# A change to a kernel

A Trainium2 kernel in Tile for eight cores. Each change is traced through the code before it is run; then its result is given, and at the end why.

## The inputs

From the reference program:

~~~python
kernel_name = 'mk_macaron_d2_jaxref_r8_6a3c23'
~~~

The reference program's inputs, by name, type and shape, before any split over the cores:

~~~text
L0_attn_hidden_states: bfloat16 [1, 1024, 512]
L0_attn_Wq: bfloat16 [512, 4096]
L0_attn_bq: bfloat16 [4096]
L0_attn_Wk: bfloat16 [512, 4096]
L0_attn_bk: bfloat16 [4096]
L0_attn_Wv: bfloat16 [512, 4096]
L0_attn_bv: bfloat16 [4096]
L0_attn_Wo: bfloat16 [4096, 512]
L0_attn_bo: bfloat16 [512]
L0_attn_gq: bfloat16 [4096]
L0_attn_gk: bfloat16 [4096]
L0_ffn_w12: bfloat16 [1024, 512]
L0_ffn_b12: bfloat16 [1024]
L0_ffn_w3: bfloat16 [512, 512]
L0_ffn_b3: bfloat16 [512]
L1_attn_Wq: bfloat16 [4096, 512]
L1_attn_bq: bfloat16 [4096]
L1_attn_Wk: bfloat16 [1024, 512]
L1_attn_bk: bfloat16 [1024]
L1_attn_Wv: bfloat16 [1024, 512]
L1_attn_bv: bfloat16 [1024]
L1_attn_Wo: bfloat16 [512, 4096]
L1_attn_M: bfloat16 [8, 128, 128]
L1_attn_z: bfloat16 [8, 128]
L1_ffn_w_gate: bfloat16 [1376, 512]
L1_ffn_w_up: bfloat16 [1376, 512]
L1_ffn_w_down: bfloat16 [512, 1376]
~~~

## The kernel

This version passes the check below.

~~~python
from contextlib import ExitStack
import concourse.bass as bass
from concourse import mybir
from concourse.masks import make_identity
BF = mybir.dt.bfloat16
F32 = mybir.dt.float32
I8 = mybir.dt.int8
AF = mybir.ActivationFunctionType
OP = mybir.AluOpType
AX = mybir.AxisListType
GROUPS = [list(range(8))]
NUDGE = 1.0 + 2.0**-22
HALF = 0.5 - 2.0**-16
SCALE = 128.0**-0.5
EPS_HI, EPS_LO = 9.98377799987793e-07, 1.622538547962904e-09
PARTS = ((0, 256, 2), (256, 416, 2), (416, 512, 4))
GOOD = 128 * 32 * 8
def input_shard_spec():
    c = ("core_a", "core_b", "hbm")
    return {
        "L0_attn_hidden_states": (None, c, None),
        "L0_attn_Wq": (None, c),
        "L0_attn_Wk": (None, c),
        "L0_attn_Wv": (None, c),
        "L0_attn_bq": (c,),
        "L0_attn_bk": (c,),
        "L0_attn_bv": (c,),
        "L0_attn_gq": (c,),
        "L0_attn_gk": (c,),
        "L0_attn_Wo": (c, None),
        "L1_attn_Wo": (None, c),
        "L1_attn_M": (c, None, None),
    }
class X:
    def __init__(self, halves):
        self.h = halves
class K:
    def __init__(self, tc, ins, outs, pools):
        self.tc, self.nc, self.ins, self.outs = tc, tc.nc, ins, outs
        self.const, self.work, self.ps = pools
        self.n = 0
    def one(self, shape, dt=BF, name=None, tag=None, bufs=1):
        self.n += 1
        name = name or f"c{self.n}"
        return self.const.tile(shape, dt, name=name, tag=tag or name, bufs=bufs)
    def stage(self, shape, name):
        return self.const.tile(shape, BF, name=name, tag="stage", bufs=1)
    def xr(self, dt=F32):
        return self.const.tile([128, 512], dt, name="xr", tag="xr", bufs=2)
    def psb(self, shape=(128, 512), dt=F32):
        return self.ps.tile(list(shape), dt, name="pb", tag="pb", bufs=4)
    def psa(self, shape=(128, 1024), dt=F32):
        return self.ps.tile(list(shape), dt, name="pa", tag="pa", bufs=2)
    def banks(self):
        t = self.psa((128, 2, 512))
        return X([t[:, 0, 0:256], t[:, 1, 0:256]])
    def wide(self):
        return X([self.psa()[:, 0:256] for hf in range(2)])
    def settle(self, x, after=None):
        st = self.stats()
        xs = self.xr()
        for hf in range(2):
            self.bn(st, hf, x.h[hf])
        if after:
            after(st[0:1, 1, 0:1])
        for hf in range(2):
            self.nc.scalar.copy(xs[:, hf * 256:hf * 256 + 256], x.h[hf])
        return xs[:], st
    def chain(self, *seq):
        info = mybir.DependencyInfo(mybir.DependencyClass.NoSync, mybir.DependencyReason.DATA)
        for a, b in zip(seq, seq[1:]):
            self.tc.add_manual_dep(b.ins, a.ins.name, info, reason="engine order")
    def evac(self, eng, out, in_):
        if eng == "h":
            self.nc.scalar.mul(out, in_, 0.5)
        elif eng == "v":
            self.nc.vector.tensor_copy(out, in_)
        else:
            self.nc.scalar.copy(out, in_)
    def load(self):
        nc, ins = self.nc, self.ins
        self.mhalf = self.one([128, 1], F32, "mhalf")
        nc.vector.memset(self.mhalf[:], -0.5)
        self.x0 = self.one([128, 512], BF, "x0")
        nc.sync.dma_start(self.x0[:], ins["L0_attn_hidden_states"][0])
        self.w12T = self.one([128, 4, 1024], BF, "w12T")
        self.w3T = self.one([128, 4, 512], BF, "w3T")
        for c in (slice(0, 512), slice(512, 1024)):
            nc.sync.dma_start_transpose(self.w12T[:, :, c], ins["L0_ffn_w12"][c])
        for k in (0, 2):
            nc.sync.dma_start_transpose(self.w3T[:, k:k + 2], ins["L0_ffn_w3"][:, k * 128:k * 128 + 256])
        self.ident = self.one([128, 128], BF, "ident")
        make_identity(nc, self.ident[:])
        self.dummy = self.one([128, 1], F32, "dummy")
        nc.scalar.activation(self.dummy[:], self.mhalf[:], AF.Silu)
        self.ones = self.one([128, 512], BF, "ones")
        nc.vector.memset(self.ones[:], 1.0)
        self.b12 = self.one([128, 1024], BF, "b12r")
        nc.vector.memset(self.b12[:], 0.0)
        nc.scalar.dma_start(self.b12[0:1, :], ins["L0_ffn_b12"][:].unsqueeze(0))
        self.b12h = self.one([128, 128], BF, "b12h")
        nc.gpsimd.memset(self.b12h[:], 0.0)
        self.bq1 = self.one([128, 128], BF, "bq1r")
        nc.vector.memset(self.bq1[:], 0.0)
        self.b3 = self.one([128, 512], BF, "b3b")
        nc.vector.memset(self.b3[:], 0.0)
        nc.scalar.dma_start(self.b3[0:1, :], ins["L0_ffn_b3"][:].unsqueeze(0))
        self.bo = self.one([128, 512], BF, "bob")
        nc.vector.memset(self.bo[:], 0.0)
        self.rh = []
        for i in range(4):
            t = self.one([128, 128], BF, f"rh{i}")
            nc.vector.memset(t[:], 0.0)
            self.rh.append(t)
        self.eps = self.one([128, 8], BF, "eps")
        nc.gpsimd.memset(self.eps[:], 0.0)
        nc.gpsimd.memset(self.eps[0:1, :], EPS_HI)
        nc.gpsimd.memset(self.eps[32:33, :], EPS_LO)
        self.half = self.one([128, 128], BF, "half")
        nc.gpsimd.memset(self.half[:], 0.5)
        self.W = {}
        self.wqkv = self.one([128, 3, 4, 512], BF, "wqkv", "wqkv")
        self.wload(0, "Wq")
        rows = self.one([28, 128], BF, "rows")
        r = 0
        self.col = {}
        for nm, key, cnt in (("bq", "L0_attn_bq", 4), ("bk", "L0_attn_bk", 4),
                             ("bv", "L0_attn_bv", 4), ("gq", "L0_attn_gq", 4), ("gk", "L0_attn_gk", 4)):
            nc.sync.dma_start(rows[r:r + cnt], ins[key].rearrange("(h d) -> h d", d=128))
            self.col[nm] = r
            r += cnt
        nc.sync.dma_start(rows[r:r + 8], ins["L1_attn_z"][:, :])
        self.col["z"] = r
        self.rows = rows
    def wload(self, i, nm):
        self.nc.sync.dma_start(self.wqkv[:, i], self.ins["L0_attn_" + nm].rearrange("(k p) n -> p k n", p=128))
        self.W[nm] = self.wqkv[:, i]
    def gate(self, ap):
        self.nc.gpsimd.tensor_copy(ap, self.xg[0:1, 1, 0, 0, 0:1])
    def load_late(self):
        nc, ins = self.nc, self.ins
        self.gate(self.wqkv[0:1, 1, 0, 0:1])
        self.wload(1, "Wk")
        self.gate(self.wqkv[0:1, 2, 0, 0:1])
        self.wload(2, "Wv")
        self.gate(self.bo[0:1, 0:1])
        nc.sync.dma_start(self.bo[0:1], ins["L0_attn_bo"][:].unsqueeze(0))
        self.gate(self.b12h[0:1, 0:1])
        nc.sync.dma_start(self.b12h[0:8], ins["L0_ffn_b12"].rearrange("(h d) -> h d", d=128))
        self.gate(self.bq1[0:1, 0:1])
        nc.sync.dma_start(self.bq1[0:8], ins["L1_attn_bq"].rearrange("(h g d) -> h g d", g=4, d=128)[:, 0])
        t = self.one([128, 4, 512], BF, "Wo")
        self.gate(t[0:1, 0, 0:1])
        nc.sync.dma_start(t[:], ins["L0_attn_Wo"].rearrange("(h d) n -> d h n", d=128))
        self.W["Wo"] = t
    def load_turned(self):
        nc, ins = self.nc, self.ins
        turn = nc.sync.dma_start_transpose
        self.m1T = self.one([128, 128], BF, "m1T")
        turn(self.m1T[:].unsqueeze(1), ins["L1_attn_M"][0])
        self.wo1T = self.stage([128, 4, 512], "wo1T")
        turn(self.wo1T[:], ins["L1_attn_Wo"][:, :])
        self.wq1T = self.one([128, 4, 1024], BF, "wq1T")
        for h in range(8):
            turn(self.wq1T[:, :, h * 128:(h + 1) * 128], ins["L1_attn_Wq"][h * 512:h * 512 + 128])
        self.gT = self.one([128, 4, 1376], BF, "gT")
        turn(self.gT[:], ins["L1_ffn_w_gate"][:, :])
    def load_turned2(self):
        nc, ins = self.nc, self.ins
        turn = nc.sync.dma_start_transpose
        self.uT = self.one([128, 4, 1376], BF, "uT")
        nc.gpsimd.tensor_copy(self.uT[0:1, 0, 0:1], self.L[0:1, 0, 7:8])
        turn(self.uT[:], ins["L1_ffn_w_up"][:, :])
        self.dT = self.one([128, 11, 512], BF, "dT")
        nc.gpsimd.tensor_copy(self.dT[0:1, 0, 0:1], self.L[0:1, 1, 3:4])
        turn(self.dT[:, 0:10], ins["L1_ffn_w_down"][:, 0:1280])
        turn(self.dT[:, 10:11], ins["L1_ffn_w_down"][:, 1248:1376])
        nc.gpsimd.memset(self.dT[0:32, 10], 0.0)
    def consts(self):
        nc = self.nc
        nc.vector.tensor_tensor(self.E[:], self.ident[:, 0:8].unsqueeze(2).to_broadcast([128, 8, 128]),
                                self.ident[:, 8:16].unsqueeze(2).to_broadcast([128, 8, 128]), op=OP.add)
    def prep_cols(self):
        nc = self.nc
        p = self.psb([128, 28], BF)
        nc.tensor.transpose(p[:], self.rows[:], self.ident[0:28, 0:28])
        self.cols = self.one([128, 28], F32, "cols")
        nc.vector.tensor_copy(self.cols[:], p[:])
        z = self.col["z"]
        self.zT = self.one([128, 8], BF, "zT")
        nc.vector.tensor_copy(self.zT[:], self.cols[:, z:z + 8])
        g = self.one([128, 4], F32, "gqk")
        a, b = self.col["gq"], self.col["gk"]
        nc.vector.tensor_mul(g[:], self.cols[:, a:a + 4], self.cols[:, b:b + 4])
        self.gqk = self.one([128, 4], F32, "gqks")
        nc.vector.tensor_scalar(self.gqk[:], g[:], SCALE * 4096.0, None, op0=OP.mult)
    def warm(self):
        nc = self.nc
        p = self.psa()
        for i in range(9):
            nc.tensor.matmul(p[:, 0:512], lhsT=self.ones[:, 0:128], rhs=self.ones[:], start=True, stop=True)
    def pre0(self, xt):
        self.E = self.one([128, 8, 128], BF, "E")
        self.nc.gpsimd.tensor_copy(self.E[0:1, 0, 0:1], xt[0:1, 2, 0:1])
        self.xg = self.one([128, 2, 8, 2, 128], BF, "xg", "A")
        self.nc.gpsimd.tensor_copy(self.xg[0:1, 0, 0, 0, 0:1], xt[0:1, 2, 0:1])
    def fill(self, p, n):
        for i in range(n):
            self.nc.tensor.matmul(p[:], lhsT=self.ident[:], rhs=self.w12T[:, 0, 0:512], start=True, stop=True)
    def fill_after(self, dep, n):
        p = self.psb()
        self.nc.scalar.copy(p[0:1, 0:1], dep)
        self.fill(p, n)
    def prep_mw(self):
        nc = self.nc
        w = self.wo1T
        nc.gpsimd.tensor_tensor(w[:, 0:2], w[:, 0:2], w[:, 2:4], op=OP.add)
        nc.gpsimd.tensor_tensor(w[:, 0], w[:, 0], w[:, 1], op=OP.add)
        p = self.psb()
        nc.tensor.matmul(p[:], lhsT=self.m1T[:], rhs=w[:, 0], start=True, stop=True)
        self.mw = self.one([128, 512], BF, "mw")
        nc.vector.tensor_copy(self.mw[:], p[:])
    def exchange(self, out_t, in_t, **kw):
        with self.tc.collective(replica_groups=GROUPS, shared_outs=[out_t], sems=1) as cc:
            (s,) = cc.sems
            inc = cc.remote_dma_broadcast_einops(out_t, in_t, remote_sem=s, **kw)
            cc.wait_inc(s, inc, acquire=[out_t])
    def gather(self, xt):
        nc = self.nc
        with self.tc.collective(replica_groups=GROUPS, shared_outs=[self.xg[:]], sems=2) as cc:
            incs = [cc.remote_dma_broadcast_einops(self.xg[:, hf], xt[:, hf * 2:hf * 2 + 2], remote_sem=cc.sems[hf],
                                                   repeat="R p k t -> S p R k t") for hf in range(2)]
            for hf in range(2):
                cc.wait_inc(cc.sems[hf], incs[hf], acquire=[self.xg[:, hf]])
    def stats(self):
        return self.work.tile([128, 2, 6], F32, name="bst")
    def bn(self, st, hf, x):
        self.nc.vector.bn_stats(st[:, hf], x)
        if hf == 0:
            self.nc.gpsimd.tensor_scalar(st[:, 0, 2:3], st[:, 0, 2:3], 512 * 1e-5, None, op0=OP.add)
    def ln_T(self, x, st, evac="vv"):
        nc = self.nc
        mv = self.work.tile([128, 2], F32, name="bmv")
        nc.vector.bn_aggr(mv[:], st[:])
        rs = self.work.tile([128, 1], F32, name="brs")
        nc.gpsimd.tensor_tensor(rs[:], mv[:, 1:2], self.mhalf[:], op=OP.pow)
        xh = self.work.tile([128, 512], BF, name="xh")
        xt = self.work.tile([128, 4, 128], BF, name="xt")
        for hf in range(2):
            c = slice(hf * 256, hf * 256 + 256)
            nc.vector.tensor_scalar(xh[:, c], x[:, c], mv[:, 0:1], rs[:, 0:1], op0=OP.subtract, op1=OP.mult)
            p = self.psb([128, 256], BF)
            for k in range(2):
                nc.tensor.transpose(p[:, k * 128:(k + 1) * 128], xh[:, hf * 256 + k * 128:hf * 256 + (k + 1) * 128], self.ident[:])
            self.evac(evac[hf], xt[:, hf * 2:hf * 2 + 2].rearrange("p k t -> p (k t)"), p[:])
        return xt
    def split(self, x, dep, name):
        nc = self.nc
        if name == "x1":
            t = self.one([128, 2, 512], BF, name)
        else:
            t = self.work.tile([128, 2, 512], BF, name=name, tag="sqr", bufs=6)
        nc.scalar.copy(t[:, 0], x)
        nc.gpsimd.tensor_copy(t[0:1, 1, 0:1], dep)
        nc.vector.tensor_tensor(t[:, 1], x, t[:, 0], op=OP.subtract)
        return [t[:, 0], t[:, 1]]
    def resid(self, x, res, bias=None, mul=None):
        for hf in range(2):
            c = slice(hf * 256, hf * 256 + 256)
            for i, t in enumerate(res):
                self.nc.tensor.matmul(x.h[hf], lhsT=self.ident[:], rhs=t[:, c], start=(i == 0), stop=False)
            if bias is not None:
                self.nc.tensor.matmul(x.h[hf], lhsT=mul[:], rhs=bias[:, c], start=False, stop=False)
    def ffn0(self, x, st, out, res=None, pre=None, hook=None):
        nc = self.nc
        xt = self.ln_T(x, st, "sv" if pre else "vv")
        if pre:
            pre(xt)
        if res is None:
            res = self.split(x, xt[0:1, 2, 0:1], "x2")
        halves = (slice(0, 256), slice(256, 512))
        ab = [[self.psb()[:, 0:256] for hf in range(2)] for b in range(2)]
        order = ((0, 0), (0, 1), (1, 0), (1, 1)) if pre else ((0, 0), (1, 0), (0, 1), (1, 1))
        sg = self.work.tile([128, 512], F32, name="sg0", tag="sg1")
        x4 = self.work.tile([128, 4, 128], BF, name="x4")
        for n, (b, hf) in enumerate(order):
            r = b * 4 + hf * 2
            if not pre:
                nc.tensor.matmul(ab[b][hf], lhsT=self.b12h[:], rhs=self.E[:, r:r + 2].rearrange("p h t -> p (h t)"),
                                 start=True, stop=False)
            for j in range(2):
                p = ab[b][hf][:, j * 128:(j + 1) * 128]
                c0 = (r + j) * 128
                if pre:
                    nc.tensor.matmul(p, lhsT=self.b12[:, c0:c0 + 128], rhs=self.ones[:, 0:128], start=True, stop=False)
                for k in range(4):
                    nc.tensor.matmul(p, lhsT=self.w12T[:, k, c0:c0 + 128], rhs=xt[:, k], start=False, stop=(k == 3 and (j == 1 or bool(pre))))
        for hf, c in enumerate(halves):
            nc.scalar.activation(sg[:, c], ab[0][hf], AF.Silu)
            nc.vector.scalar_tensor_tensor(x4[:].rearrange("p m t -> p (m t)")[:, c], ab[1][hf], 0.5, sg[:, c],
                                           op0=OP.mult, op1=OP.mult)
        self.resid(out, res, self.b3, self.half)
        for m2 in range(2):
            for hf, c in enumerate(halves):
                for m in (m2 * 2, m2 * 2 + 1):
                    nc.tensor.matmul(out.h[hf], lhsT=x4[:, m], rhs=self.w3T[:, m, c], start=False, stop=(m == 3))
        return self.settle(out, hook or (lambda dep: self.fill_after(dep, 5)))
    def ffn1(self, x, st, out, last=False):
        nc = self.nc
        xt = self.ln_T(x, st)
        q = self.work.tile([128, 11, 128], BF, name="interq", tag="ctxT")
        A, D = [], []
        for ms in ((0, 1, 2), (3, 4, 5), (6, 7, 8), (9, 10)):
            pg, pu = self.psb(), self.psb()
            for p, wT in ((pg, self.gT), (pu, self.uT)):
                for j, m in enumerate(ms):
                    for k in range(4):
                        nc.tensor.matmul(p[:, j * 128:(j + 1) * 128], lhsT=wT[:, k, min(m * 128, 1248):min(m * 128, 1248) + 128],
                                         rhs=xt[:, k], start=(k == 0), stop=(k == 3))
            n = len(ms) * 128
            sg = self.work.tile([128, 512], F32, name="sg1")
            A.append(nc.scalar.activation(sg[:, 0:n], pg[:, 0:n], AF.Silu, scale=1.0 / 128.0))
            v = self.work.tile([128, 512], F32, name="v1")
            D.append(nc.vector.scalar_tensor_tensor(v[:, 0:n], pu[:, 0:n], NUDGE, sg[:, 0:n], op0=OP.mult, op1=OP.mult))
            s = self.work.tile([128, 512], F32, name="tr")
            A.append(nc.scalar.activation(s[:, 0:n], v[:, 0:n], AF.Sign))
            i8 = self.work.tile([128, 512], I8, name="i8", bufs=4)
            D.append(nc.vector.scalar_tensor_tensor(i8[:, 0:n], s[:, 0:n], -0.5, v[:, 0:n], op0=OP.mult, op1=OP.add))
            qs = q[:, ms[0]:ms[-1] + 1].rearrange("p m t -> p (m t)")
            if ms[0] == 6:
                A.append(nc.scalar.mul(qs, i8[:, 0:n], 128.0))
            else:
                D.append(nc.vector.tensor_scalar(qs, i8[:, 0:n], 128.0, None, op0=OP.mult))
        sg0, tr0, sg1, tr1, sg2, tr2, q2, sg3, tr3 = A
        self.chain(sg0, tr0, sg1, tr1, sg2, sg3, tr2, tr3, q2)
        v0, a0, q0, v1, a1, q1, v2, a2, v3, a3, q3 = D
        self.chain(v0, a0, v1, q0, a1, v2, q1, v3, a2, a3, q3)
        T = []
        so = self.stats()
        o8 = self.work.tile([128, 512], I8, name="o8", tag="i8", bufs=4)
        pd = [self.psb() for hf in range(2)]
        order = ([(m, 0) for m in range(6)] + [(m, 1) for m in range(5)] + [(m, 0) for m in range(6, 11)]
                 + [(m, 1) for m in range(5, 11)])
        self.chain(*[nc.tensor.matmul(pd[hf][:, 0:256], lhsT=q[:, m], rhs=self.dT[:, m, hf * 256:hf * 256 + 256],
                                      start=(m == 0), stop=(m == 10)) for m, hf in order])
        for hf in range(2):
            c = slice(hf * 256, hf * 256 + 256)
            p = pd[hf]
            s = self.work.tile([128, 512], F32, name="s2", tag="tr")
            nc.scalar.activation(s[:, 0:256], p[:, 0:256], AF.Sign)
            T.append(nc.vector.scalar_tensor_tensor(o8[:, c], s[:, 0:256], -HALF, p[:, 0:256], op0=OP.mult, op1=OP.add))
            T.append(nc.vector.scalar_tensor_tensor(out[:, c], o8[:, c], 0.5, x[:, c], op0=OP.mult, op1=OP.add))
            if not last:
                self.bn(so, hf, out[:, c])
        if last:
            self.chain(*T)
        else:
            self.fill(p, 9)
        return so
    def attn1(self, x, st, out, pd):
        nc = self.nc
        xt = self.ln_T(x, st)
        nc.scalar.activation(self.dummy[:], xt[:, 0, 0:1], AF.Exp)
        res = self.split(x, xt[0:1, 2, 0:1], "x2")
        sq = self.work.tile([128, 1024], BF, name="sq", tag="ctxT")
        sn = self.work.tile([128, 8, 128], BF, name="sn", tag="ctxT")
        snf = sn[:].rearrange("p h t -> p (h t)")
        groups = ((0, 1), (2, 3), (4, 5), (6, 7))
        ps = []
        for hs in groups:
            p = self.psb()
            ps.append(p)
            nc.tensor.matmul(p[:, 0:len(hs) * 128], lhsT=self.bq1[:], rhs=self.E[:, hs[0]:hs[-1] + 1].rearrange("p h t -> p (h t)"),
                             start=True, stop=False)
            for j, h in enumerate(hs):
                for k in range(4):
                    nc.tensor.matmul(p[:, j * 128:(j + 1) * 128], lhsT=self.wq1T[:, k, h * 128:(h + 1) * 128],
                                     rhs=xt[:, k], start=False, stop=(k == 3 and h == hs[-1]))
        halves = (slice(0, 256), slice(256, 512))
        self.resid(out, res)
        A, D = [], []
        rb = self.work.tile([128, 8], BF, name="rb")
        for g, hs in enumerate(groups):
            p = ps[g]
            n = len(hs) * 128
            t = slice(hs[0] * 128, hs[0] * 128 + n)
            nr = self.work.tile([128, 512], F32, name="nr", tag="tr")
            ex = self.work.tile([128, 512], F32, name="ex", tag="sg1")
            A.append(nc.scalar.activation(nr[:, 0:n], p[:, 0:n], AF.Relu, scale=-1.0))
            A.append(nc.scalar.activation(ex[:, 0:n], nr[:, 0:n], AF.Exp, scale=-1.0))
            D.append(nc.vector.scalar_tensor_tensor(sq[:, t], p[:, 0:n], 0.0, ex[:, 0:n], op0=OP.max, op1=OP.add))
            for h in hs:
                nc.tensor.matmul(pd[:, h:h + 1], lhsT=self.ones[:, 0:128], rhs=self.eps[:, h:h + 1], start=True, stop=False)
                nc.tensor.matmul(pd[:, h:h + 1], lhsT=sq[:, h * 128:h * 128 + 128], rhs=self.zT[:, h:h + 1],
                                 start=False, stop=True)
            with nc.allow_low_precision(reason="bf16 matmul operand"):
                D.append(nc.vector.reciprocal(rb[:, hs[0]:hs[-1] + 1], pd[:, hs[0]:hs[-1] + 1]))
            for j, h in enumerate(hs):
                nc.tensor.matmul(p[:, j * 128:(j + 1) * 128], lhsT=rb[:, h:h + 1].to_broadcast([128, 128]), rhs=self.ident[:],
                                 start=True, stop=True)
            D.append(nc.vector.tensor_tensor(snf[:, t], p[:, 0:n], sq[:, t], op=OP.mult))
        a0, e0, a1, e1, a2, e2, a3, e3 = A
        self.chain(a0, e0, a1, a2, e1, e2, a3, e3)
        s0, r0, n0, s1, r1, n1, s2, r2, n2, s3, r3, n3 = D
        self.chain(s0, r0, s1, n0, r1, s2, s3, r2, n1, r3, n2, n3)
        seq = [(h, hf) for h in range(6) for hf in range(2)] + [(h, hf) for hf in range(2) for h in (6, 7)]
        self.chain(*[nc.tensor.matmul(out.h[hf], lhsT=sn[:, h], rhs=self.mwall[:, h, halves[hf]],
                                      start=False, stop=(h == 7)) for h, hf in seq])
        return self.settle(out, lambda dep: self.fill_after(dep, 4))
    def qk_mm(self, p, nm, h, ks):
        for half in range(2):
            for k in ks:
                self.nc.tensor.matmul(p[:, half * 512:(half + 1) * 512], lhsT=self.W[nm][:, k, h * 128:(h + 1) * 128],
                                      rhs=self.xg[:, k // 2, half * 4:half * 4 + 4, k % 2], start=(k == 0), stop=(k == 3))
    def qk_proj(self, nm, dst, bias, h, late=None, p=None):
        nc = self.nc
        if p is None:
            p = self.psa()
            self.qk_mm(p, nm, h, range(4))
        sq = self.work.tile([128, 1024], BF, name="sqr", tag="sqr", bufs=6)
        b = self.cols[:, bias + h:bias + h + 1]
        n = 512 if h == 3 else 1024
        for a in range(0, 1024, n):
            c = slice(a, a + n)
            if late:
                nc.scalar.activation(sq[:, c], p[:, c], AF.Square, bias=b)
            else:
                nc.scalar.activation(dst[:, h, c], p[:, c], AF.Identity, bias=b)
                nc.vector.tensor_tensor(sq[:, c], dst[:, h, c], dst[:, h, c], op=OP.mult)
        if late:
            dep = late()
            for c in (slice(0, 512), slice(512, 1024)):
                nc.gpsimd.tensor_copy(dst[0:1, h, c][:, 0:1], dep)
                nc.vector.tensor_scalar(dst[:, h, c], p[:, c], b, None, op0=OP.add)
        return sq
    def v_proj(self, j, eng, after=None):
        nc = self.nc
        p = self.psb()
        if after is not None:
            nc.tensor.matmul(p[:, 0:1], lhsT=after, rhs=self.ones[:, 0:1], start=True, stop=True)
        for k in range(4):
            nc.tensor.matmul(p[:], lhsT=self.xg[:, k // 2, j, k % 2], rhs=self.W["Wv"][:, k], start=(k == 0), stop=(k == 3))
        self.evac(eng, self.v[:, j, :, 0:128], p[:].rearrange("p (h d) -> p h d", h=4))
    def sumsq(self, sqs):
        nc = self.nc
        pst = self.psb([128, 8])
        for j in range(8):
            for i, t in enumerate(sqs):
                nc.tensor.matmul(pst[:, j:j + 1], lhsT=t[:, j * 128:(j + 1) * 128],
                                 rhs=self.ones[:, 0:1], start=(i == 0), stop=(i == len(sqs) - 1))
        sts = self.work.tile([128, 8], F32, name="sts")
        nc.vector.tensor_scalar(sts[:], pst[:], 4096 * 1e-6 / 8, None, op0=OP.add)
        stg = self.work.tile([128, 8, 8], F32, name="stg")
        self.exchange(stg[:], sts[:], repeat="R p f -> S p R f")
        return stg
    def rms(self, stg):
        nc = self.nc
        ss = self.work.tile([128, 4, 8], F32, name="ss")
        nc.gpsimd.tensor_tensor(ss[:], stg[:, 0:4], stg[:, 4:8], op=OP.add)
        nc.gpsimd.tensor_tensor(ss[:, 0:2], ss[:, 0:2], ss[:, 2:4], op=OP.add)
        nc.gpsimd.tensor_tensor(ss[:, 0], ss[:, 0], ss[:, 1], op=OP.add)
        rs = []
        for c in (slice(0, 2), slice(2, 8)):
            n = c.stop - c.start
            r = self.one([128, n], F32)
            nc.gpsimd.tensor_tensor(r[:], ss[:, 0, c], self.mhalf[:].to_broadcast([128, n]), op=OP.pow)
            rs.append(r)
        return rs
    def rms_turn(self, rs, rh):
        nc = self.nc
        for c in (slice(0, 2), slice(2, 8)):
            r = rs[0 if c.start == 0 else 1][:]
            nc.gpsimd.tensor_copy(rh[:, c], r)
            c2 = slice(c.start + 8, c.stop + 8)
            nc.gpsimd.tensor_tensor(rh[:, c2], r, rh[:, c], op=OP.subtract)
        p = self.psb([128, 128], BF)
        nc.tensor.transpose(p[:], rh[:], self.ident[:])
        rT = self.work.tile([128, 128], BF, name="rhT")
        nc.vector.tensor_copy(rT[:], p[:])
        return rT
    def rms_rows(self, rT):
        nc = self.nc
        p = self.psa()
        for j in range(8):
            nc.tensor.matmul(p[:, j * 128:(j + 1) * 128], lhsT=self.E[:, j], rhs=rT[:], start=True, stop=True)
        rows = self.one([128, 1024], F32, "rows32", "rows32")
        for half in range(2):
            nc.scalar.copy(rows[:, half * 512:(half + 1) * 512], p[:, half * 512:(half + 1) * 512])
        return rows
    def qkv(self):
        nc, c = self.nc, self.col
        self.qr = self.one([128, 4, 1024], BF, "qr")
        self.kT = self.one([128, 4, 1024], BF, "kT")
        self.v = self.one([128, 8, 4, 129], BF, "v")
        nc.vector.memset(self.v[:, :, :, 128:129], 1.0)
        ps = [self.psa(), self.psa()]
        for ks in ((0, 1), (2, 3)):
            for h in range(2):
                self.qk_mm(ps[h], "Wq", h, ks)
        sq = [self.qk_proj("Wq", self.qr, c["bq"], h, p=ps[h]) for h in range(2)]
        nc.vector.tensor_tensor(sq[0][:], sq[0][:], sq[1][:], op=OP.add)
        for h in range(2, 4):
            sq.append(self.qk_proj("Wq", self.qr, c["bq"], h))
            if h == 2:
                nc.vector.tensor_tensor(sq[0][:], sq[0][:], sq[2][:], op=OP.add)
        sq = [sq[0], sq[3]]
        sk = [self.qk_proj("Wk", self.kT, c["bk"], 0)]
        rq = self.rms(self.sumsq(sq))
        t = self.qk_proj("Wk", self.kT, c["bk"], 1)
        nc.vector.tensor_tensor(sk[0][:], sk[0][:], t[:], op=OP.add)
        sk.append(self.qk_proj("Wk", self.kT, c["bk"], 2))
        rT = []
        def turn():
            rT.append(self.rms_turn(rq, self.rh[0]))
            self.v_proj(0, "s")
            rT.append(self.rms_rows(rT[0]))
            return rT[0][0:1, 0:1]
        sk.append(self.qk_proj("Wk", self.kT, c["bk"], 3, turn))
        rows = rT[1]
        sgk = self.sumsq(sk)
        for j in range(1, 4):
            self.v_proj(j, "s")
        for h in range(2):
            self.scale_q(h, rows, self.gqk)
        self.qrows = rows
        self.rk = self.rms(sgk)
    def scale_q(self, h, rows, g):
        for half in range(2):
            sl = slice(half * 512, half * 512 + 512)
            self.nc.vector.scalar_tensor_tensor(self.qr[:, h, sl], self.qr[:, h, sl], g[:, h:h + 1],
                                                rows[:, sl], op0=OP.mult, op1=OP.mult)
    def scale_k(self):
        rows = self.rms_rows(self.rms_turn(self.rk, self.rh[3]))
        for h in range(4):
            self.nc.vector.tensor_tensor(self.kT[:, h], self.kT[:, h], rows[:], op=OP.mult)
    def scores(self, h):
        nc = self.nc
        if h % 2 == 0:
            P = [self.work.tile([128, 4, 1024], BF, name="P") for i in range(2)]
        else:
            P = [self.one([128, 4, 1024], BF, f"PA{h}", "A"), self.one([128, 4, 1024], BF, f"PB{h}", "wqkv")]
        for j in range(8):
            s = self.psa()
            for ch in range(2):
                sl = slice(ch * 512, ch * 512 + 512)
                nc.tensor.matmul(s[:, sl], lhsT=self.kT[:, h, j * 128:(j + 1) * 128], rhs=self.qr[:, h, sl],
                                 start=True, stop=True)
            nc.scalar.activation(P[j // 4][:, j % 4], s[:], AF.Exp, scale=self.rk[0][:, j:j + 1] if j < 2 else self.rk[1][:, j - 2:j - 1])
        return P
    def pv(self, h, P, ctx):
        nc = self.nc
        bv = self.col["bv"] + h
        for ch in range(2):
            cx = self.work.tile([128, 4, 128], BF, name="cx", bufs=4)
            for i2 in range(2):
                pv = self.psb([128, 2, 129])
                i0 = ch * 4 + i2 * 2
                for a in range(2):
                    i = i0 + a
                    for j in range(8):
                        nc.tensor.matmul(pv[:, a], lhsT=P[j // 4][:, j % 4, i * 128:(i + 1) * 128], rhs=self.v[:, j, h],
                                         start=(j == 0), stop=(j == 7))
                rl = self.L[:, h, i0:i0 + 2].unsqueeze(2)
                nc.vector.reciprocal(rl, pv[:, :, 128:129])
                nc.vector.tensor_tensor(cx[:, i2 * 2:i2 * 2 + 2], pv[:, :, 0:128], rl.to_broadcast([128, 2, 128]), op=OP.mult)
            c = ctx[ch][:, h]
            if h < 3:
                nc.sync.dma_start_transpose(c.rearrange("p (i q) -> p i q", i=4), cx[:].rearrange("p i d -> p (i d)"))
                nc.gpsimd.tensor_scalar(c, c, self.cols[:, bv:bv + 1], None, op0=OP.add)
            else:
                pT = self.psb([128, 512], BF)
                for i in range(4):
                    nc.tensor.transpose(pT[:, i * 128:(i + 1) * 128], cx[:, i], self.ident[:])
                nc.vector.tensor_scalar(c, pT[:], self.cols[:, bv:bv + 1], None, op0=OP.add)
    def oproj(self, ctx, part):
        nc = self.nc
        c0, c1, n = PARTS[part]
        w = c1 - c0
        for i0 in range(0, 8, n):
            p = self.psb([128, n, w])
            for a in range(n):
                i = i0 + a
                for h in range(4):
                    nc.tensor.matmul(p[:, a], lhsT=ctx[i // 4][:, h, (i % 4) * 128:(i % 4 + 1) * 128],
                                     rhs=self.W["Wo"][:, h, c0:c1], start=(h == 0), stop=(h == 3))
            self.evac("vs"[i0 // n % 2], self.osb[part][:, i0:i0 + n, 0:w], p[:])
    def ctx_tiles(self, nm):
        return [self.work.tile([128, 4, 512], BF, name=f"{nm}{i}", tag="ctxT") for i in range(2)]
    def attention(self):
        nc = self.nc
        self.osb = [self.one([128, 8, (256, 160, 98)[i]], BF, f"osb{i}") for i in range(3)]
        self.L = self.one([128, 4, 8], F32, "L")
        ctx = self.ctx_tiles("ctxT")
        P = {}
        for i in range(5):
            if i < 4:
                P[i] = self.scores(i)
            if i == 0:
                self.load_turned()
                for j in range(4, 8):
                    self.v_proj(j, "v", P[0][0][:, j - 5, 0:128] if j > 4 else self.qr[:, 0, 512:640])
                g = self.one([128, 4], F32, "gqk2")
                nc.vector.tensor_copy(g[:], self.v[:, 7, 3, 124:128])
                nc.vector.tensor_copy(g[:], self.gqk[:])
                for h in range(2, 4):
                    self.scale_q(h, self.qrows, g)
            if i > 0:
                self.pv(i - 1, P.pop(i - 1), ctx)
            if i == 2:
                self.prep_mw()
                self.load_turned2()
                nc.vector.memset(self.rh[0][:, 8:16], 0.0)
        self.oproj(ctx, 0)
        self.oproj(ctx, 1)
        g = self.one([128, 32], F32, "grd")
        gs = self.one([128, 1], F32, "grs")
        Lf = self.L[:].rearrange("p u i -> p (u i)")
        nc.vector.tensor_scalar(g[:], Lf, 1e-30, None, op0=OP.is_ge)
        nc.vector.scalar_tensor_tensor(g[:], Lf, 1e30, g[:], op0=OP.is_le, op1=OP.mult)
        nc.vector.tensor_reduce(gs[:], g[:], axis=AX.X, op=OP.add)
        nc.vector.tensor_copy(self.osb[2][:, :, 96:98], gs[:].unsqueeze(1).to_broadcast([128, 8, 2]))
        self.oproj(ctx, 2)
    def attention_safe(self):
        nc = self.nc
        self.scale_k()
        ctx = self.ctx_tiles("ctxS")
        for ch in range(2):
            for h in range(4):
                pT = self.psb([128, 512], BF)
                for i in range(4):
                    q0 = ch * 512 + i * 128
                    s = self.psa()
                    for a in range(2):
                        nc.tensor.matmul(s[:, a * 512:(a + 1) * 512], lhsT=self.qr[:, h, q0:q0 + 128],
                                         rhs=self.kT[:, h, a * 512:(a + 1) * 512], start=True, stop=True)
                    mx = self.work.tile([128, 1], F32, name="mx")
                    nc.vector.tensor_reduce(mx[:], s[:], axis=AX.X, op=OP.max)
                    nc.vector.tensor_scalar(mx[:], mx[:], -1.0, None, op0=OP.mult)
                    l = self.work.tile([128, 1], F32, name="lsum")
                    Pq = self.work.tile([128, 1024], BF, name="Pq", tag="sqr", bufs=6)
                    nc.scalar.activation(Pq[:], s[:], AF.Exp, bias=mx[:, 0:1], accum_out=l[:])
                    nc.vector.reciprocal(l[:], l[:])
                    pt = self.psb([128, 8, 128], BF)
                    for j in range(8):
                        nc.tensor.transpose(pt[:, j], Pq[:, j * 128:(j + 1) * 128], self.ident[:])
                    PT = self.work.tile([128, 8, 128], BF, name="PT", tag="P")
                    nc.vector.tensor_copy(PT[:], pt[:])
                    pv = self.psb([128, 128])
                    for j in range(8):
                        nc.tensor.matmul(pv[:], lhsT=PT[:, j], rhs=self.v[:, j, h, 0:128], start=(j == 0), stop=(j == 7))
                    cx = self.work.tile([128, 128], BF, name="cxs", tag="cx", bufs=4)
                    nc.vector.tensor_scalar(cx[:], pv[:], l[:, 0:1], None, op0=OP.mult)
                    nc.tensor.transpose(pT[:, i * 128:(i + 1) * 128], cx[:], self.ident[:])
                bv = self.col["bv"] + h
                nc.vector.tensor_scalar(ctx[ch][:, h], pT[:], self.cols[:, bv:bv + 1], None, op0=OP.add)
        for part in range(3):
            self.oproj(ctx, part)
    def post(self, res, first):
        nc = self.nc
        nc.scalar.activation(self.dummy[:], self.osb[2][:, 7, 0:1], AF.Silu)
        r0 = self.work.tile([128, 8, 256], BF, name="rcv0", tag="P")
        r1 = self.work.tile([128, 2064], BF, name="rcv1", tag="P")
        rcv = [r0[:], r1[:, 0:1280].rearrange("p (r f) -> p r f", r=8), r1[:, 1280:2064].rearrange("p (r f) -> p r f", r=8)]
        with self.tc.collective(replica_groups=GROUPS, shared_outs=[r0[:], r1[:]], sems=3) as cc:
            incs = [cc.remote_dma_broadcast_einops(rcv[i], self.osb[i][:], remote_sem=cc.sems[i],
                                                   rearrange="R p S f -> S p R f") for i in range(3)]
            for i in range(3):
                cc.wait_inc(cc.sems[i], incs[i], acquire=[rcv[i]])
        if first:
            self.mwall = self.one([128, 8, 512], BF, "mwall", "C")
            self.exchange(self.mwall[:], self.mw[:], repeat="R p f -> S p R f")
        x2 = self.wide()
        self.resid(x2, res, self.bo, self.ones[:, 0:128])
        for i, (a, b, n) in enumerate(PARTS):
            if i == 2:
                self.fill_after(rcv[1][0:1, 7, 0:1], 4)
            for r in range(8):
                nc.tensor.matmul(x2.h[a // 256][:, a % 256:a % 256 + b - a], lhsT=self.ident[:],
                                 rhs=rcv[i][:, r, 0:b - a], start=False, stop=(r == 7 and b % 256 == 0))
        x2, st = self.settle(x2, lambda dep: self.fill_after(dep, 4))
        x3, st = self.ffn0(x2, st, self.wide(), hook=lambda dep: self.fill_after(dep, 4))
        x4 = self.xr()
        st = self.ffn1(x3, st, x4[:])
        pa = [self.psa() for hf in range(2)]
        x5, st = self.attn1(x4[:], st, X([t[:, 0:256] for t in pa]), pa[0][:, 512:520])
        if first:
            tot = self.one([128, 1], BF, "tot")
            with nc.allow_low_precision(reason="small integers"):
                nc.vector.tensor_reduce(tot[:], rcv[2][:, :, 96:97].rearrange("p r c -> p c r"), axis=AX.X, op=OP.add)
            pc = self.psb([128, 8])
            nc.tensor.matmul(pc[0:1, 0:1], lhsT=tot[:], rhs=self.ones[:, 0:1], start=True, stop=True)
            self.cnt = self.one([1, 1], mybir.dt.int32, "cnt")
            nc.vector.tensor_copy(self.cnt[:], pc[0:1, 0:1])
        x6 = self.one([128, 512], BF, "x6")
        self.ffn1(x5, st, x6[:], last=True)
        ov = self.outs[0][0].rearrange("(r p) f -> p r f", r=8)
        fin = self.one([128, 2, 8, 256], BF, "fin", "A")
        with self.tc.collective(replica_groups=GROUPS, shared_outs=[fin[:]], sems=2) as cc:
            incs = [cc.remote_dma_broadcast_einops(fin[:, hf], x6[:, hf * 256:hf * 256 + 256], remote_sem=cc.sems[hf],
                                                   repeat="R p f -> S p R f") for hf in range(2)]
            for hf in range(2):
                cc.wait_inc(cc.sems[hf], incs[hf], acquire=[fin[:, hf]])
        for hf in range(2):
            (nc.sync, nc.scalar)[hf].dma_start(ov[:, :, hf * 256:hf * 256 + 256], fin[:, hf])
def kernel(tc, ins, outs):
    nc = tc.nc
    with ExitStack() as es:
        const = es.enter_context(tc.tile_pool(name="const", bufs=1))
        work = es.enter_context(tc.tile_pool(name="work", bufs=2))
        ps = es.enter_context(tc.psum_pool(name="ps", bufs=2))
        k = K(tc, ins, outs, (const, work, ps))
        k.load()
        st = k.stats()
        for hf in range(2):
            k.bn(st, hf, k.x0[:, hf * 256:hf * 256 + 256])
        k.warm()
        x = X([k.psb()[:, 0:256] for hf in range(2)])
        x, st = k.ffn0(k.x0[:], st, x, res=[k.x0[:]], pre=k.pre0)
        xt = k.ln_T(x, st, "sv")
        k.gather(xt)
        nc.scalar.activation(k.dummy[:], k.xg[:, 0, 0, 0, 0:1], AF.Exp)
        res = k.split(x, xt[0:1, 2, 0:1], "x1")
        k.consts()
        k.prep_cols()
        k.fill_after(xt[0:1, 2, 0:1], 9)
        k.load_late()
        k.qkv()
        k.attention()
        k.post(res, True)
        good = nc.values_load(k.cnt[:], min_val=0, max_val=GOOD)
        with tc.If(good < GOOD):
            k.attention_safe()
            k.post(res, False)
~~~

## The check

Each version is built for the chip and then run in the instruction-level simulator with its race detector on. The run must end, and the outputs must be finite and agree with the reference within bounds. A version can fail by a data race, a semaphore race, a deadlock, NaN or inf, wrong values, a read of memory that it has not written, or a refusal by the build. The simulator fills memory that was never written with NaN and refuses most reads of bytes that still belong to an earlier tile. Tile gives a tile its slot at its first write; tiles of one tag take their slots in the order in which the code first writes them, while other ready work may be reordered; a deadlock over slots is found when the kernel is built.

## Change 1, to the kernel above

~~~diff
--- before.py
+++ after.py
@@ -265,12 +265,9 @@
         nc.vector.tensor_tensor(t[:, 1], x, t[:, 0], op=OP.subtract)
         return [t[:, 0], t[:, 1]]
     def resid(self, x, res, bias=None, mul=None):
-        for hf in range(2):
-            c = slice(hf * 256, hf * 256 + 256)
-            for i, t in enumerate(res):
-                self.nc.tensor.matmul(x.h[hf], lhsT=self.ident[:], rhs=t[:, c], start=(i == 0), stop=False)
-            if bias is not None:
-                self.nc.tensor.matmul(x.h[hf], lhsT=mul[:], rhs=bias[:, c], start=False, stop=False)
+        ops = ([(mul, bias)] if bias is not None else []) + [(self.ident, t) for t in res]
+        return [self.nc.tensor.matmul(x.h[hf], lhsT=w[:], rhs=t[:, hf * 256:hf * 256 + 256], start=(i == 0), stop=False)
+                for i, (w, t) in enumerate(ops) for hf in range(2)]
     def ffn0(self, x, st, out, res=None, pre=None, hook=None):
         nc = self.nc
         xt = self.ln_T(x, st, "sv" if pre else "vv")
@@ -357,7 +354,7 @@
         else:
             self.fill(p, 9)
         return so
-    def attn1(self, x, st, out, pd):
+    def attn1(self, x, st, out):
         nc = self.nc
         xt = self.ln_T(x, st)
         nc.scalar.activation(self.dummy[:], xt[:, 0, 0:1], AF.Exp)
@@ -366,18 +363,19 @@
         sn = self.work.tile([128, 8, 128], BF, name="sn", tag="ctxT")
         snf = sn[:].rearrange("p h t -> p (h t)")
         groups = ((0, 1), (2, 3), (4, 5), (6, 7))
-        ps = []
+        mm = nc.tensor.matmul
+        ps, B, P = [], [], []
         for hs in groups:
             p = self.psb()
             ps.append(p)
-            nc.tensor.matmul(p[:, 0:len(hs) * 128], lhsT=self.bq1[:], rhs=self.E[:, hs[0]:hs[-1] + 1].rearrange("p h t -> p (h t)"),
-                             start=True, stop=False)
-            for j, h in enumerate(hs):
-                for k in range(4):
-                    nc.tensor.matmul(p[:, j * 128:(j + 1) * 128], lhsT=self.wq1T[:, k, h * 128:(h + 1) * 128],
-                                     rhs=xt[:, k], start=False, stop=(k == 3 and h == hs[-1]))
+            B.append(mm(p[:, 0:256], lhsT=self.bq1[:], rhs=self.E[:, hs[0]:hs[1] + 1].rearrange("p h t -> p (h t)"),
+                        start=True, stop=False))
+            P.append([mm(p[:, j * 128:(j + 1) * 128], lhsT=self.wq1T[:, k, h * 128:(h + 1) * 128], rhs=xt[:, k],
+                         start=False, stop=(k == 3 and j == 1))
+                      for ks in ((0, 1), (2, 3)) for j, h in enumerate(hs) for k in ks])
         halves = (slice(0, 256), slice(256, 512))
-        self.resid(out, res)
+        R = self.resid(out, res)
+        dn, bc = [], []
         A, D = [], []
         rb = self.work.tile([128, 8], BF, name="rb")
         for g, hs in enumerate(groups):
@@ -389,23 +387,25 @@
             A.append(nc.scalar.activation(nr[:, 0:n], p[:, 0:n], AF.Relu, scale=-1.0))
             A.append(nc.scalar.activation(ex[:, 0:n], nr[:, 0:n], AF.Exp, scale=-1.0))
             D.append(nc.vector.scalar_tensor_tensor(sq[:, t], p[:, 0:n], 0.0, ex[:, 0:n], op0=OP.max, op1=OP.add))
-            for h in hs:
-                nc.tensor.matmul(pd[:, h:h + 1], lhsT=self.ones[:, 0:128], rhs=self.eps[:, h:h + 1], start=True, stop=False)
-                nc.tensor.matmul(pd[:, h:h + 1], lhsT=sq[:, h * 128:h * 128 + 128], rhs=self.zT[:, h:h + 1],
-                                 start=False, stop=True)
+            dn.append([])
+            pd = p[:, 256:258]
+            for i, h in enumerate(hs):
+                dn[g].append(mm(pd[:, i:i + 1], lhsT=self.ones[:, 0:128], rhs=self.eps[:, h:h + 1], start=True, stop=False))
+                dn[g].append(mm(pd[:, i:i + 1], lhsT=sq[:, h * 128:h * 128 + 128], rhs=self.zT[:, h:h + 1],
+                                start=False, stop=True))
             with nc.allow_low_precision(reason="bf16 matmul operand"):
-                D.append(nc.vector.reciprocal(rb[:, hs[0]:hs[-1] + 1], pd[:, hs[0]:hs[-1] + 1]))
-            for j, h in enumerate(hs):
-                nc.tensor.matmul(p[:, j * 128:(j + 1) * 128], lhsT=rb[:, h:h + 1].to_broadcast([128, 128]), rhs=self.ident[:],
-                                 start=True, stop=True)
+                D.append(nc.vector.reciprocal(rb[:, hs[0]:hs[-1] + 1], pd[:]))
+            bc.append([mm(p[:, j * 128:(j + 1) * 128], lhsT=rb[:, h:h + 1].to_broadcast([128, 128]), rhs=self.ident[:],
+                          start=True, stop=True) for j, h in enumerate(hs)])
             D.append(nc.vector.tensor_tensor(snf[:, t], p[:, 0:n], sq[:, t], op=OP.mult))
         a0, e0, a1, e1, a2, e2, a3, e3 = A
-        self.chain(a0, e0, a1, a2, e1, e2, a3, e3)
+        self.chain(a0, e0, a1, e1, a2, a3, e2, e3)
         s0, r0, n0, s1, r1, n1, s2, r2, n2, s3, r3, n3 = D
-        self.chain(s0, r0, s1, n0, r1, s2, s3, r2, n1, r3, n2, n3)
-        seq = [(h, hf) for h in range(6) for hf in range(2)] + [(h, hf) for hf in range(2) for h in (6, 7)]
-        self.chain(*[nc.tensor.matmul(out.h[hf], lhsT=sn[:, h], rhs=self.mwall[:, h, halves[hf]],
-                                      start=False, stop=(h == 7)) for h, hf in seq])
+        self.chain(s0, s1, r0, r1, n0, s2, s3, n1, r2, r3, n2, n3)
+        O = [mm(out.h[hf], lhsT=sn[:, h], rhs=self.mwall[:, h, halves[hf]], start=False, stop=(h == 7))
+             for h, hf in [(h, hf) for h in range(6) for hf in range(2)] + [(h, hf) for hf in range(2) for h in (6, 7)]]
+        self.chain(*(R[0:2] + B[0:2] + P[0] + P[1] + B[2:4] + P[2] + P[3] + dn[0] + dn[1] + bc[0] + R[2:4] + bc[1] + O[0:4]
+                     + dn[2] + dn[3] + O[4:8] + bc[2] + bc[3] + O[8:16]))
         return self.settle(out, lambda dep: self.fill_after(dep, 4))
     def qk_mm(self, p, nm, h, ks):
         for half in range(2):
@@ -681,8 +681,7 @@
         x3, st = self.ffn0(x2, st, self.wide(), hook=lambda dep: self.fill_after(dep, 4))
         x4 = self.xr()
         st = self.ffn1(x3, st, x4[:])
-        pa = [self.psa() for hf in range(2)]
-        x5, st = self.attn1(x4[:], st, X([t[:, 0:256] for t in pa]), pa[0][:, 512:520])
+        x5, st = self.attn1(x4[:], st, self.wide())
         if first:
             tot = self.one([128, 1], BF, "tot")
             with nc.allow_low_precision(reason="small integers"):
~~~

### Trace

Step 1. The hunks in order.
- `resid`: one list `ops`, bias pair first when present, then `(self.ident, t)`. The loop runs i outside and hf inside, and it returns the matmuls.
- `attn1` signature loses `pd`.
- Projections: handles are kept in `B` and `P`; the k order becomes (0,1) for both heads, then (2,3). `R` is taken from `resid`.
- Denominators: `pd = p[:, 256:258]`, inside each group's own `pb` bank. `dn` and `bc` collect handles.
- New orders for chains A and D, and one PE chain over R, B, P, dn, bc, O.
- `post`: `self.wide()` replaces the two `psa` tiles and the column range 512:520.

Step 2. `resid` operands. With bias, ops[0] = (mul, bias): `lhsT=w[:]` is `self.half` or `self.ones[:, 0:128]`, both [128,128] bf16, and the rhs is a 256-column piece of `b3` or `bo`. Those are the operands of before. In `b3`, row 0 is the loaded bias and the other rows are memset to 0, so half × b3 gives 0.5·b3 on every partition. `bo` is memset and then loaded in `load_late`. Each operand has a writer.

Step 3. Does start=True at i == 0 still cover each half once, with no other half in its bank? At i=0, hf=0 starts x.h[0] and hf=1 starts x.h[1]. The callers pass two `psb` tiles, or `wide()`, which makes two `psa` tiles. The Trainium skill's PSUM page says a first matmul clears the bits of its whole 2 KiB bank over the quadrants written; the two halves sit in different tiles, hence different banks. The interleaving therefore erases nothing. The sum changes only in fp32 order: bias+hi+lo rather than hi+lo+bias. That is rounding in the last bit; a few int8 steps in `ffn1` could flip, as any rounding could flip them.

Step 4. First-write order of the slots in `ffn0`: previously out.h[0] then out.h[1]; now still h[0] then h[1]. Unchanged.

Step 5. Projections. Group 0: B[0] starts over columns 0:256 with bq1; then j=0 k=0,1; j=1 k=0,1; j=0 k=2,3; j=1 k=2,3. All have start=False, and stop falls on k=3, j=1, which is the last of the list. Eight matmuls, every (j,k) once. B[0] covers all 256 columns first, so the bits are set before the accumulation. Group 3 has hs=(6,7) and E[:, 6:8]; the same count.

Step 6. Can the denominators damage the scores in the same bank? Columns 256:258 of a [128,512] F32 tile lie in its one bank. `dn[g][0]` has start=True and clears the bits of 0:256, but not the data. The scores are complete by then: P[0] and P[1] precede dn[0] in the chain, P[2] and P[3] as well. No later matmul accumulates on 0:256, since `bc` uses start=True, stop=True. The second start, for i=1, clears column 256's bit after its own pair (eps, then sq·z) has ended, so no later add is lost. bc j=1 clears bc j=0's bits, again after completion. The data stays for n_g to read.

Step 7. Could the eps matmul, which needs no sq, write the bank while ScalarE reads `p` for a_g or VectorE for s_g? The columns are disjoint, yet a same-bank pair raises PSUM_COLLISION on trn2 by the PSUM page. The tile framework tracks this by bank within one tensor for two engines, and `pd` is a view of `p`, the same tensor. In program order A and s_g come before dn, so dn[g][0] waits for s_g, which itself waits for e_g and a_g. Next r_g reads pd; bc writes after it, through rb as well; n_g reads after bc. Every cross-engine pair in the bank is ordered.

Step 8. PE chain against the data, looking for a cycle. R has 4 entries: hi h0, hi h1, lo h0, lo h1. R[0:2] needs `t[:,0]` from the ScalarE copy and the `pa` slots; earlier `pa` tiles (x2, x3) are freed when `settle` has copied them. B[0:2], P[0], P[1] need xt. B[2:4] needs `pb` slots held by the transposes of `ln_T`, freed by VectorE evacuations that depend on nothing in the chain.
dn[0] needs s0; dn[1] needs s1; bc[0] needs r0. The VectorE chain starts s0, s1, r0, r1, n0: r1 needs dn[1], ahead of bc[0] on PE; n0 needs bc[0]. R[2:4] needs t1, which depends on x, t0 and the xt gate only. bc[1] needs r1, done. O[0:4] is h=0,1 × hf, needing n0. 

Step 9. Middle and last. s2 and s3 follow n0 and need e2, e3. dn[2], dn[3] stand after O[0:4], which needs only n0. n1 needs bc[1], earlier on PE. O[4:8] is h=2,3, needing n1. r2 and r3 need dn[2], dn[3], ahead of O[4:8]. bc[2], bc[3] need r2, r3. O[8:16] is h=4,5 twice, then h=6,7 for hf 0, then hf 1, needing n2, n3, which need bc[2], bc[3]. No edge points backward. All 16 O are used; stop at h=7 ends each half. R[2:4] precedes O, and R[0:2] carries the only start.

Step 10. ScalarE chain with two-slot tags. nr (`tr`): a2 takes nr0's slot after e0, a3 takes nr1's after e1; both precede in a0,e0,a1,e1,a2,a3. ex (`sg1`): e2 needs s0 to have read ex0, e3 needs s1; both lead the VectorE chain. First-write order is nr0..nr3 and ex0..ex3, as in the code. No slot cycle follows.

Step 11. Do the dependencies of an earlier instruction on a later one build? B[0] now waits for R[1], traced later. The old chain v0,a0,v1,q0 already makes q0 wait for the later v1, so the helper accepts this form. The psb sequence afterwards: `fill_after` in `settle` needs ps0, freed after n0. It is reached.

Step 12. `wide()` gives [:,0:256] of two `psa` tiles, as before; columns 512:520 are no longer used by anything. The names `P`, `B`, `mm` shadow nothing read later in `attn1`; `halves` is still defined. The reciprocal writes rb [128,2] bf16 from pd[:] [128,2] inside the low-precision context. Legal.

Step 13. Weighing. No fault was found. The riskiest new access is the eps matmul into a bank whose scores ScalarE and VectorE still read; it closes on `pd = p[:, 256:258]` being a view of the tracked tile, issued in the code after the `scalar_tensor_tensor` that reads `p`. Second is the long PE chain, which closes on the order in steps 8 to 10. A pass is forecast.

Verdict before the run: it passes the check (chance of passing: 86 in 100).

### Result

The version passed the check.

## Why change 1 passed

A near version deadlocked:

~~~text
concourse.bass_interp.DeadlockException: Deadlock detected!
Core 0, ins I-1651, InstMatmult from kernel.py::269 deadlocked waiting for instruction I-1665, InstMatmult from kernel.py::397 to start in instruction I-1651
Core 0, ins I-1652, InstMatmult from kernel.py::269 deadlocked waiting for instruction I-1651, InstMatmult from kernel.py::269 to start in instruction I-1652
Core 0, ins I-1659, InstMatmult from kernel.py::392 deadlocked waiting for instruction I-1651, InstMatmult from kernel.py::269 to start in instruction I-1659
Core 0, ins I-1660, InstMatmult from kernel.py::393 deadlocked waiting for instruction I-1659, InstMatmult from kernel.py::392 to start in instruction I-1660
[cut]
~~~

From that version to this one:

~~~diff
--- before.py
+++ after.py
@@ -355,5 +355,5 @@
             self.fill(p, 9)
         return so
-    def attn1(self, x, st, out, pd):
+    def attn1(self, x, st, out):
         nc = self.nc
         xt = self.ln_T(x, st)
@@ -389,10 +389,11 @@
             D.append(nc.vector.scalar_tensor_tensor(sq[:, t], p[:, 0:n], 0.0, ex[:, 0:n], op0=OP.max, op1=OP.add))
             dn.append([])
-            for h in hs:
-                dn[g].append(mm(pd[:, h:h + 1], lhsT=self.ones[:, 0:128], rhs=self.eps[:, h:h + 1], start=True, stop=False))
-                dn[g].append(mm(pd[:, h:h + 1], lhsT=sq[:, h * 128:h * 128 + 128], rhs=self.zT[:, h:h + 1],
+            pd = p[:, 256:258]
+            for i, h in enumerate(hs):
+                dn[g].append(mm(pd[:, i:i + 1], lhsT=self.ones[:, 0:128], rhs=self.eps[:, h:h + 1], start=True, stop=False))
+                dn[g].append(mm(pd[:, i:i + 1], lhsT=sq[:, h * 128:h * 128 + 128], rhs=self.zT[:, h:h + 1],
                                 start=False, stop=True))
             with nc.allow_low_precision(reason="bf16 matmul operand"):
-                D.append(nc.vector.reciprocal(rb[:, hs[0]:hs[-1] + 1], pd[:, hs[0]:hs[-1] + 1]))
+                D.append(nc.vector.reciprocal(rb[:, hs[0]:hs[-1] + 1], pd[:]))
             bc.append([mm(p[:, j * 128:(j + 1) * 128], lhsT=rb[:, h:h + 1].to_broadcast([128, 128]), rhs=self.ident[:],
                           start=True, stop=True) for j, h in enumerate(hs)])
@@ -681,6 +682,5 @@
         x4 = self.xr()
         st = self.ffn1(x3, st, x4[:])
-        pa = [self.psa() for hf in range(2)]
-        x5, st = self.attn1(x4[:], st, X([t[:, 0:256] for t in pa]), pa[0][:, 512:520])
+        x5, st = self.attn1(x4[:], st, self.wide())
         if first:
             tot = self.one([128, 1], BF, "tot")
~~~

The new PE chain holds the residual matmuls back: `bc[0] + R[2:4] + bc[1]`. `R[2]` therefore waits for `bc[0]`, which needs `rb` from the reciprocal, which needs `dn[0]`. This works only if `dn[0]` does not need `R[2]`. The line that keeps it so is `pd = p[:, 256:258]`: the denominators lie in their group's `pb` tile, which `resid` never writes.

In the near version `pd` was `pa[0][:, 512:520]`, inside the tile that holds `out.h[0]`. Its message says I-1651 (`resid`, likely `R[2]`, the second write of `out.h[0]`) waits for I-1665, likely the last matmul of `bc[0]`; I-1659, likely the first of `dn[0]`, waits for I-1651. With the reciprocal between `dn[0]` and `bc[0]` the cycle closes.

The deciding rule, that a matmul waits for an earlier-traced matmul into its tile to start, even in other columns, is read from the message; the printed code does not show the tracker. Columns 512:520 are a second bank, so bank overlap alone does not explain it. The original kernel also put `pd` in `pa[0]`, but `resid` was in no chain there and could run first.

On a chip. No chip run of this version is shown, and a pass in the simulator leaves that open.

The trace in hindsight. The forecast was right. One detail of step 8 is false: `B[0:2]` reads `bq1` and `E`, not `xt`; only `P[0]` and `P[1]` read `xt`, and nothing turns on it.

Steps 8 and 9 decided it: they walked the PE chain and found no edge backward. They followed the reads of `rb`, `t[:, 1]` and `sn`, but did not ask whether `dn[0]` shares a tile with `R[2:4]`, which are traced before it and chained after `bc[0]`. Step 12 noted that columns 512:520 fell out of use without drawing that consequence.

Step 13 ranked the bank of the scores first and the chain second; the near version's run shows the danger in the chain. Step 11 rested on an older chain of the same form, and the pass settles that the helper takes it here. Step 7, about accesses to one bank, still rests on its own argument: nothing shown says that the simulator checks for bank collisions.

To carry over. When a manual chain moves earlier-traced matmuls behind later results, check whether any instruction producing those results touches the same tile as the delayed matmuls, even in other columns.
